# A change to a kernel

A Trainium2 kernel in raw Bass. Each change is traced through the code before it is run; then its result is given, and at the end why.

## The inputs

From the reference program:

~~~python
kernel_name = 'mk_decoder_postln_d2_seqx_r4_6bc367'
~~~

The reference program's inputs, by name, type and shape:

~~~text
x: float32 [4, 512, 256]
ctx_1024: float32 [4, 1024, 256]
L0_attn_norm_w: float32 [256]
L0_attn_Wq: float32 [256, 1024]
L0_attn_Wkv: float32 [256, 2048]
L0_attn_Wo: float32 [1024, 256]
L0_attn_q_gamma: float32 [16, 64]
L0_attn_k_gamma: float32 [16, 64]
L0_xattn_x1: float32 [1024, 256]
L0_xattn_W1: float32 [256, 256]
L0_xattn_b1: float32 [256]
L0_xattn_W2: float32 [256, 256]
L0_xattn_b2: float32 [256]
L0_xattn_W3: float32 [256, 256]
L0_xattn_b3: float32 [256]
L0_ffn_router_w: float32 [256, 8]
L0_ffn_w1: float32 [8, 256, 1024]
L0_ffn_b1: float32 [8, 1024]
L0_ffn_w2: float32 [8, 1024, 256]
L0_ffn_b2: float32 [8, 256]
L0_ffn_gamma: float32 [8, 256]
L0_ffn_beta: float32 [8, 256]
L1_attn_Wq: float32 [256, 256]
L1_attn_Wk: float32 [256, 256]
L1_attn_Wv: float32 [256, 256]
L1_attn_Wc: float32 [256, 256]
L1_attn_terrace_mix: float32 [64]
L1_attn_index_decays: float32 [16, 64]
L1_attn_mega_decays: float32 [16]
L1_xattn_ln_gamma: float32 [256]
L1_xattn_ln_beta: float32 [256]
L1_xattn_w_q: float32 [256, 1024]
L1_xattn_w_kv: float32 [256, 2048]
L1_xattn_w_out: float32 [1024, 256]
L1_xattn_b_out: float32 [256]
L1_xattn_gate: float32 [1]
L1_ffn_rW1: float32 [256, 512]
L1_ffn_rb1: float32 [512]
L1_ffn_rW2: float32 [512, 4]
L1_ffn_rb2: float32 [4]
L1_ffn_We1: float32 [4, 256, 1024]
L1_ffn_be1: float32 [4, 1024]
L1_ffn_We2: float32 [4, 1024, 256]
L1_ffn_be2: float32 [4, 256]
~~~

## The kernel

This version passes the check below. Parts that the changes do not touch are left out, as marked.

~~~python
from contextlib import ExitStack
import concourse.bass as bass
from concourse import mybir
F32 = mybir.dt.float32
F32R = mybir.dt.float32r
BF16 = mybir.dt.bfloat16
ALU = mybir.AluOpType
ACT = mybir.ActivationFunctionType
AX = mybir.AxisListType
P = 128
B = 4
L = 512
# ... lines 13 to 15 left out
SC = 1024
LN_EPS = 1e-5
SLOTS = 23 * 256
ds = bass.ds
class Shared:
    def after_wait(self, engine):
        engine.sem_inc(self.passed[engine.engine], 1)
# ... lines 23 to 53 left out
class Norm:
    def __init__(self, nc, c, name):
# ... lines 56 to 63 left out
        self.ve_ready = nc.alloc_semaphore(f"{name}_ve_ready")
# ... lines 65 to 86 left out
def l0_attention(nc, g, x, norm_w, wq, wkv, wo, q_gamma_t, k_gamma_t):
# ... lines 88 to 91 left out
    with ExitStack() as c:
        def sb(name, shape, dt=F32):
            return c.enter_context(nc.sbuf_tensor("a0_" + name, shape, dt))
        def sem(name):
            return nc.alloc_semaphore("a0_" + name)
# ... lines 97 to 117 left out
        E = sb("E", [P, 4, TC, L])
        es1 = sb("es1", [P, 2, L])
        es = sb("es", [P, 4, L])
# ... lines 121 to 132 left out
        o_ready, den_ready = sem("o_ready"), sem("den_ready")
# ... lines 134 to 137 left out
        def _(sp):
            for kc in range(KC):
                rows = slice(kc * P, kc * P + P)
                sp.dma_start(w_qkv[:, kc, 0, :], wq[rows, :]).then_inc(w_loaded, 16)
                sp.dma_start(w_qkv[:, kc, 1:3, :], wkv[rows, :].rearrange("p (s n) -> p s n", s=2)).then_inc(w_loaded, 16)
# ... lines 143 to 148 left out
        def _(pool):
# ... lines 150 to 156 left out
            with pool.Fori(0, B) as b:
# ... lines 158 to 164 left out
                def key_sums(p, h):
# ... lines 166 to 169 left out
                    e = E[:, n % 4, :, :]
                    pool.tensor_tensor(es1[:, :, :], e[:, 0:2, :], e[:, 2:4, :], ALU.add).then_inc(es1_ready, 1)
                    pool.wait_ge(es1_ready, b * H + n + 1)
                    pool.tensor_tensor(es[:, n % 4, :], es1[:, 0, :], es1[:, 1, :], ALU.add).then_inc(es_ready, 1)
# ... lines 174 to 184 left out
        def _(act):
# ... lines 186 to 199 left out
            with act.Fori(0, B) as b:
# ... lines 201 to 203 left out
                def keep_raw(p, chunks):
                    for t in chunks:
                        act.wait_ge(proj_ready, b * TC * NP + TC * p + t + 1)
                        if t == 0 and p >= 4:
                            act.wait_ge(o_ready, b * NP + p - 3)
# ... lines 209 to 219 left out
                def exps(p, h):
                    n = 2 * p + h
                    if n >= 4:
                        act.wait_ge(o_ready, b * NP + p - 1)
                        act.wait_ge(es_ready, b * H + n - 3)
                    for k in range(TC):
                        act.wait_ge(s_ready, b * H * TC + n * TC + k + 1)
                        act.activation(E[:, n % 4, k, :], bank[:, k % 2, :], ACT.Tanh, scale=1.0 / CLAMP).then_inc(tanh_ready, 1)
# ... lines 228 to 232 left out
                    act.activation(E[:, n % 4, :, :], E[:, n % 4, :, :], ACT.Exp, scale=CLAMP * DH ** -0.5).then_inc(e_ready, 1)
# ... lines 234 to 243 left out
        def _(dve):
# ... lines 245 to 249 left out
            dve.sem_inc(ln.banks_free, TC)
# ... lines 251 to 256 left out
            with dve.Fori(0, B) as b:
# ... lines 258 to 282 left out
                def normalise(p):
# ... lines 284 to 288 left out
                    dve.wait_ge(o_ready, b * NP + p + 1)
# ... lines 290 to 310 left out
                dve.sem_inc(ln.banks_free, TC)
# ... lines 312 to 316 left out
        def _(pe):
            with pe.Fori(0, B) as b:
# ... lines 319 to 355 left out
                def values(p, chunks):
                    for k in chunks:
                        for h in range(2):
# ... lines 359 to 363 left out
                            i = pe.matmul(bank[DH * h:DH * h + DH, 6, :], raw[:, p % 4, k, 2 * P + DH * h:2 * P + DH * h + DH],
                                          E[:, n % 4, k, :], start=(k == 0), stop=(k == TC - 1))
                    if k == TC - 1:
                        i.then_inc(o_ready, 1)
                def denominators(p):
# ... lines 369 to 371 left out
                    for h in range(2):
                        i = pe.matmul(bank[DH * h:DH * h + DH, 7, :], g.ones[:, :], es[:, (2 * p + h) % 4, :],
# ... lines 374 to 400 left out
def l0_cross_attention(nc, g, ctx_rows, x1_t, w1_t, b1, w2_t, b2, w3_t, b3):
# ... lines 402 to 404 left out
    with ExitStack() as c:
        def sb(name, shape, dt=F32):
            return c.enter_context(nc.sbuf_tensor("c0_" + name, shape, dt))
        def sem(name):
            return nc.alloc_semaphore("c0_" + name)
        ctx = sb("ctx", [P, B * NS, D])
        x1T = sb("x1T", [P, KC, SC])
        w1, w2, w3 = sb("w1", [P, KC, D]), sb("w2", [P, KC, D]), sb("w3", [P, KC, D])
# ... lines 413 to 420 left out
        E = sb("E", [P, 2, SC])
# ... lines 422 to 438 left out
        def _(sp):
            sp.dma_start(w1[:, :, :], w1_t.rearrange("(k p) n -> p k n", p=P)).then_inc(w_loaded, 16)
            sp.dma_start(x1T[:, :, :], x1_t.rearrange("(k p) n -> p k n", p=P)).then_inc(w_loaded, 16)
            sp.dma_start(w2[:, :, :], w2_t.rearrange("(k p) n -> p k n", p=P)).then_inc(w_loaded, 16)
# ... lines 443 to 454 left out
        def _(act):
            act.dma_start(bias[:, 0, :], b1).then_inc(small_loaded, 16)
            act.dma_start(bias[:, 1, :], b2).then_inc(small_loaded, 16)
            act.dma_start(b3row[:, :], b3.partition_broadcast(P)).then_inc(small_loaded, 16)
# ... lines 459 to 464 left out
            with act.Fori(0, B) as b:
# ... lines 466 to 468 left out
                def exps(t):
# ... lines 470 to 473 left out
                    act.activation(E[:, t % 2, :], s, ACT.Exp, bias=nm[:, t:t + 1], scale=SCALE,
# ... lines 475 to 497 left out
        def _(dve):
            dve.sem_inc(ln.banks_free, TC)
            dve.tensor_copy(xs[:, :, :], X[:, 0:TC, :]).then_inc(xs_ready, 1)
            with dve.Fori(0, B) as b:
# ... lines 502 to 531 left out
                dve.sem_inc(ln.banks_free, TC)
                dve.tensor_copy(xs[:, :, :], X[:, ds((b + 1) % B * TC, TC), :]).then_inc(xs_ready, 1)
# ... lines 534 to 536 left out
        def _(pe):
# ... lines 538 to 546 left out
            with pe.Fori(0, B) as b:
# ... lines 548 to 562 left out
                def turn(t):
                    pe.wait_ge(e_ready, b * TC + t + 1)
                    for half in range(2):
                        if t >= 1:
                            pe.wait_ge(et1_kept if half else et0_kept, b * TC + t)
                        for k in range(4):
                            s = (4 * half + k) * P
                            i = pe.transpose(bank[:, 4 + half, k * P:k * P + P], E[:, t % 2, s:s + P], ident[:, :])
# ... lines 571 to 598 left out
                for e in range(KC):
                    for kc in range(KC):
                        i = pe.matmul(bank[:, e, :], w2[:, kc, e * P:e * P + P], v5T[:, kc, :],
# ... lines 602 to 611 left out
FC = FF // P
BLOCK = 256
BC = BLOCK // P
def most_blocks(experts):
    return (2 * B * L + experts * (BLOCK - 1)) // BLOCK
class Routing:
    def __init__(self, nc, c, name, experts):
# ... lines 619 to 621 left out
        self.block_expert = c.enter_context(nc.sbuf_tensor(f"{name}_block_expert", [P, self.blocks], mybir.dt.int32))
class TopTwo:
    def __init__(self, nc, c, name):
# ... lines 625 to 628 left out
        self.expert = c.enter_context(nc.sbuf_tensor(f"{name}_expert", [P, 8], mybir.dt.int32))
# ... lines 630 to 636 left out
    def number_experts(self, pool):
        pool.iota(self.expert[:, :], pattern=[[1, 8]], base=0, channel_multiplier=0).then_inc(self.numbered, 1)
    def find(self, dve):
# ... lines 640 to 647 left out
        dve.tensor_copy(self.expert_f[:, :], self.expert[:, :]).then_inc(self.index_ready, 1)
# ... lines 649 to 652 left out
class Slots:
    def __init__(self, nc, c, name, experts, routing):
        def sb(n, shape, dt=F32):
            return c.enter_context(nc.sbuf_tensor(f"{name}_{n}", shape, dt))
        self.experts, self.routing = experts, routing
        NB = routing.blocks
        self.chosen = sb("chosen", [P, NT, 8])
        self.before = sb("before", [P, P])
        self.all = sb("all", [P, P])
        self.cum = sb("cum", [P, NT + 1, 8])
        self.number = sb("number", [P, NB], mybir.dt.int32)
        self.number_f = sb("number_f", [P, NB])
# ... lines 665 to 669 left out
        self.past = sb("past", [P, NB, 8])
        self.expert_of = sb("expert_of", [P, NB])
# ... lines 672 to 678 left out
    def constants(self, pool):
        pool.memset(self.all[:, :], 1.0).then_inc(self.made, 1)
        pool.memset(self.before[:, :], 1.0).then_inc(self.made, 1)
        pool.iota(self.number[:, :], pattern=[[1, self.routing.blocks]], base=0, channel_multiplier=0).then_inc(self.made, 1)
# ... lines 683 to 692 left out
    def assign(self, g, dve, top):
        NB, steps = self.routing.blocks, [0]
# ... lines 695 to 705 left out
        before = g.bank[:, 3, 0:P].rearrange("p (n e) -> p n e", e=8)
# ... lines 707 to 717 left out
        step(dve.tensor_tensor(self.past[:, :, :], self.number_f[:, :, None].to_broadcast([P, NB, 8]),
                               self.end[:, None, :].to_broadcast([P, NB, 8]), ALU.is_ge))
        step(dve.tensor_reduce(self.expert_of[:, :], self.past[:, :, :], AX.X, ALU.add))
        step(dve.tensor_scalar(self.routing.block_expert[:, :], self.expert_of[:, :], float(self.experts - 1), None, ALU.min))
# ... lines 722 to 726 left out
        step(dve.tensor_copy(self.routing.slot[:, :, :], self.slot_f[:, :, :]))
class TurnX:
# ... lines 729 to 734 left out
    def copy(self, g, dve, b):
        dve.tensor_copy(self.xs[:, :, :], g.X[:, ds(b % B * TC, TC), :]).then_inc(self.xs_ready, 1)
# ... lines 737 to 746 left out
def l0_router(nc, g, routing, router_w):
    E = 8
    with ExitStack() as c:
        def sb(name, shape, dt=F32):
            return c.enter_context(nc.sbuf_tensor("r0_" + name, shape, dt))
        def sem(name):
            return nc.alloc_semaphore("r0_" + name)
        w = sb("w", [P, KC, E])
        diff, weight = sb("diff", [P, NT, 1]), routing.weight
        den = sb("den", [P, NT, 1])
        turn, top = TurnX(nc, c, "r0"), TopTwo(nc, c, "r0_top")
        slots = Slots(nc, c, "r0_slots", E, routing)
# ... lines 759 to 774 left out
        def _(pe):
            pe.wait_ge(w_loaded, 16)
            with pe.Fori(0, B) as b:
# ... lines 778 to 780 left out
                for t in range(TC):
                    for kc in range(KC):
                        i = pe.matmul(g.bank[:, 2, t * E:t * E + E], turn.xTb[:, kc, t * P:t * P + P], w[:, kc, :],
# ... lines 784 to 787 left out
        def _(dve):
            dve.sem_inc(logits_kept, 1)
            turn.copy(g, dve, 0)
            with dve.Fori(0, B) as b:
# ... lines 792 to 794 left out
                dve.tensor_copy(top.score[:, ds(b * TC, TC), :],
                                g.bank[:, 2, 0:TC * E].rearrange("p (t e) -> p t e", e=E)).then_inc(logits_kept, 1)
# ... lines 797 to 807 left out
def l1_router(nc, g, routing, rw1, rb1, rw2, rb2):
    E, RC = 4, 4
    with ExitStack() as c:
        def sb(name, shape, dt=F32):
            return c.enter_context(nc.sbuf_tensor("r1_" + name, shape, dt))
        def sem(name):
            return nc.alloc_semaphore("r1_" + name)
        w1 = sb("w1", [P, KC, RC * P])
        b1 = sb("b1", [P, RC])
        w2 = sb("w2", [P, RC, E])
        b2row = sb("b2row", [P, E])
        rh = sb("rh", [P, RC, L])
        logits = sb("logits", [P, NT, E])
        mx, sub, ex = sb("mx", [P, NT]), sb("sub", [P, NT, E]), sb("ex", [P, NT, E])
        sums, rsum = sb("sums", [P, NT]), sb("rsum", [P, NT])
        turn, top = TurnX(nc, c, "r1"), TopTwo(nc, c, "r1_top")
        slots = Slots(nc, c, "r1_slots", E, routing)
        w_loaded, h_ready, rh_ready = sem("w_loaded"), sem("h_ready"), sem("rh_ready")
        logits_ready, logits_kept, padded = sem("logits_ready"), sem("logits_kept"), sem("padded")
        step_ready, exp_ready = sem("step_ready"), sem("exp_ready")
        block = c.enter_context(nc.Block())
        @block.sync
        def _(sp):
            sp.dma_start(w1[:, :, :], rw1.rearrange("(k p) n -> p k n", p=P)).then_inc(w_loaded, 16)
            sp.dma_start(w2[:, :, :], rw2.rearrange("(k p) e -> p k e", p=P)).then_inc(w_loaded, 16)
            sp.dma_start(b1[:, :], rb1).then_inc(w_loaded, 16)
            sp.dma_start(b2row[:, :], rb2.partition_broadcast(P)).then_inc(w_loaded, 16)
            sp.wait_ge(w_loaded, 64)
        @block.gpsimd
        def _(pool):
            top.number_experts(pool)
            pool.memset(top.score[:, :, :], -1.0).then_inc(padded, 1)
            slots.constants(pool)
        @block.scalar
        def _(act):
            act.wait_ge(w_loaded, 64)
            with act.Fori(0, B) as b:
                for r in range(RC):
                    if r == 0:
                        act.wait_ge(logits_kept, b + 1)
                    act.wait_ge(h_ready, b * RC + r + 1)
                    act.activation(rh[:, r, :], g.bank[:, 4 + r, :], ACT.Gelu, bias=b1[:, r:r + 1]).then_inc(rh_ready, 1)
            act.wait_ge(step_ready, 2)
            act.activation(ex[:, :, :], sub[:, :, :], ACT.Exp).then_inc(exp_ready, 1)
        @block.tensor
        def _(pe):
            pe.wait_ge(w_loaded, 64)
            with pe.Fori(0, B) as b:
                turn.turn(g, pe, b)
                pe.wait_ge(turn.xTb_ready, b * KC + KC)
                pe.wait_ge(logits_kept, b + 1)
                for r in range(RC):
                    for kc in range(KC):
                        i = pe.matmul(g.bank[:, 4 + r, :], w1[:, kc, r * P:r * P + P], turn.xTb[:, kc, :],
                                      start=(kc == 0), stop=(kc == KC - 1))
                    i.then_inc(h_ready, 1)
                pe.wait_ge(rh_ready, b * RC + RC)
                for t in range(TC):
                    for r in range(RC):
                        i = pe.matmul(g.bank[:, 2, t * E:t * E + E], rh[:, r, t * P:t * P + P], w2[:, r, :],
                                      start=(r == 0), stop=(r == RC - 1))
                i.then_inc(logits_ready, 1)
            slots.count(g, pe)
        @block.vector
        def _(dve):
            dve.sem_inc(logits_kept, 1)
            turn.copy(g, dve, 0)
            dve.wait_ge(w_loaded, 64)
            with dve.Fori(0, B) as b:
                turn.take(g, dve, b)
                turn.copy(g, dve, b + 1)
                dve.wait_ge(logits_ready, b + 1)
                dve.tensor_tensor(logits[:, ds(b * TC, TC), :], g.bank[:, 2, 0:TC * E].rearrange("p (t e) -> p t e", e=E),
                                  b2row[:, None, :].to_broadcast([P, TC, E]), ALU.add).then_inc(logits_kept, 1)
            dve.wait_ge(logits_kept, B + 1)
            dve.tensor_reduce(mx[:, :], logits[:, :, :], AX.X, ALU.max).then_inc(step_ready, 1)
            dve.wait_ge(step_ready, 1)
            dve.tensor_tensor(sub[:, :, :], logits[:, :, :], mx[:, :, None].to_broadcast([P, NT, E]), ALU.subtract).then_inc(step_ready, 1)
            dve.wait_ge(exp_ready, 1)
            dve.tensor_reduce(sums[:, :], ex[:, :, :], AX.X, ALU.add).then_inc(step_ready, 1)
            dve.wait_ge(step_ready, 3)
            dve.reciprocal(rsum[:, :], sums[:, :]).then_inc(step_ready, 1)
            dve.wait_ge(step_ready, 4)
            dve.wait_ge(padded, 1)
            dve.tensor_tensor(top.score[:, :, 0:E], ex[:, :, :], rsum[:, :, None].to_broadcast([P, NT, E]), ALU.mult).then_inc(step_ready, 1)
            dve.wait_ge(step_ready, 5)
            top.find(dve)
            for k in range(2):
                dve.tensor_copy(routing.weight[:, k, :, :], top.top[:, :, k:k + 1]).then_inc(step_ready, 1)
            dve.wait_ge(step_ready, 7)
            slots.assign(g, dve, top)
def experts(nc, g, name, E, routing, w1, b1, w2, b2, gamma=None, beta=None, eps=None, out=None):
    X, bank = g.X, g.bank
# ... lines 901 to 907 stand in the diff
        def sb(n, shape, dt=F32):
            return c.enter_context(nc.sbuf_tensor(f"{name}_{n}", shape, dt))
        def sem(n):
            return nc.alloc_semaphore(f"{name}_{n}")
        w1s = sb("w1s", [P, KC, FF])
        w1h = sb("w1h", [P, 2, KC, FF], F32R)
        w1l = sb("w1l", [P, 2, KC, FF], F32R)
        w2s = sb("w2s", [P, 2, FC, D])
        b1s = sb("b1s", [P, 2, FC])
        row = sb("row", [P, 2, rows, D])
        xs = sb("xs", [P, 2, BC, D])
        xTh = sb("xTh", [P, 2, KC, BLOCK], F32R)
        xTl = sb("xTl", [P, 2, KC, BLOCK], F32R)
        hT = sb("hT", [P, FC, BLOCK])
        xb = sb("xb", [P, BC, D])
        r, z = sb("r", [P, BC, D]), sb("z", [P, BC, D])
        o = sb("o", [P, 2, BC, D])
        st, mv = sb("st", [P, BC, 6]), sb("mv", [P, BC, 2])
        ve, rstd = sb("ve", [P, BC]), sb("rstd", [P, BC])
        fetched = sb("fetched", [P, NT, 2, D])
        first = sb("first", [P, TC, D])
        wb = sb("wb", [P, 2, TC])
# ... lines 930 to 937 stand in the diff
        h_ready, hT_ready = sem("h_ready"), sem("hT_ready")
        out_ready, out_taken = sem("out_ready"), sem("out_taken")
        xb_ready, st_ready, mv_ready = sem("xb_ready"), sem("st_ready"), sem("mv_ready")
        ve_ready, rstd_ready, z_ready, o_ready = sem("ve_ready"), sem("rstd_ready"), sem("z_ready"), sem("o_ready")
        results_fetched = [sem(f"results_fetched_{b}") for b in range(B)]
        batch_fetched, wb_ready, first_ready = sem("batch_fetched"), sem("wb_ready"), sem("first_ready")
        block = c.enter_context(nc.Block())
        def h_bank(f):
            return bank[:, (0, 1, 3)[f % 3], 0:BLOCK]
        def each_block(engine, body):
            assert NB % 2 == 1
            with engine.Fori(0, NB // 2) as pair:
                body(pair, 0, False)
                body(pair, 1, False)
            body(NB // 2, 0, True)
        def at(pair, u, per_block, extra):
            return pair * (2 * per_block) + (u * per_block + extra)
        @block.sync
        def _(sp):
            def store(pair, u):
                sp.wait_ge(o_ready, at(pair, u, BC, BC))
                sp.dma_start(result_slots[:, ds(pair * (2 * BC) + u * BC, BC), :], o[:, u, :, :]).then_inc(stored[u], 16)
            def load_rows(pair, u):
                sp.dma_start(xs[:, u, :, :], row_slots[:, ds(pair * (2 * BC) + u * BC, BC), :]).then_inc(x_loaded[u], 16)
# ... lines 962 to 976 stand in the diff
            load_rows(0, 0)
            load_rows(0, 1)
            with sp.Fori(1, NB // 2) as pair:
# ... lines 980 to 999 stand in the diff
                    sp.dma_start(out[b].rearrange("(t p) d -> p t d", p=P), X[:, b * TC:b * TC + TC, :]).then_inc(out_stored, 16)
                sp.wait_ge(out_stored, 16 * B)
        @block.scalar
        def _(act):
            def high_w1(pair, u):
                act.wait_ge(w1_loaded, at(pair, u, 16, 16))
# ... lines 1006 to 1012 stand in the diff
                if not last:
                    high_w1(pair + u, 1 - u)
            each_block(act, body)
        @block.tensor
        def _(pe):
            def turn(pair, u):
                pe.wait_ge(x_loaded[u], pair * 16 + 16)
                for kc in range(KC):
                    for t in range(BC):
                        i = pe.transpose(bank[:, 2, kc * BLOCK + t * P:kc * BLOCK + t * P + P],
                                         xs[:, u, t, kc * P:kc * P + P], g.ident[:, :])
                i.then_inc(turned, 1)
            turn(0, 0)
            def body(pair, u, last):
                pe.wait_ge(w1l_ready, at(pair, u, 1, 1))
                pe.wait_ge(xT_ready, at(pair, u, 1, 1))
                for f in range(FC):
                    if f >= 3:
                        pe.wait_ge(hT_ready, at(pair, u, FC, f - 2))
                    for kc in range(KC):
                        for n, (w, x) in enumerate(((w1l, xTh), (w1h, xTl), (w1h, xTh))):
                            i = pe.matmul(h_bank(f), w[:, u, kc, f * P:f * P + P], x[:, u, kc, :],
# ... lines 1035 to 1041 stand in the diff
                    pe.wait_ge(hT_ready, at(pair, u, FC, f + 1))
                    for t in range(BC):
                        i = pe.matmul(bank[:, 4 + 2 * u + t, 0:D], hT[:, f, t * P:t * P + P], w2s[:, u, f, :],
# ... lines 1045 to 1051 stand in the diff
            pool.wait_ge(g.slots_zeroed, 16)
            for n in range(NT):
                for k in range(2):
                    pool.indirect_dma_start(g.x_slots[0:NB * BLOCK, :], bass.IndirectOffsetOnAxis(ap=routing.slot[:, k, n:n + 1], axis=0),
# ... lines 1056 to 1062 stand in the diff
                    pool.tensor_tensor(xb[:, t, :], xs[:, u, t, :], row[:, u, 0, :], ALU.add).then_inc(xb_ready, 1)
                pool.wait_ge(mv_ready, at(pair, u, BC, BC))
                g.after_wait(pool)
                pool.tensor_scalar(ve[:, :], mv[:, :, 1], eps, 0.0, ALU.add, ALU.add).then_inc(ve_ready, 1)
                pool.wait_ge(ve_ready, at(pair, u, 1, 1))
                pool.tensor_tensor(rstd[:, :], ve[:, :], g.neg_half[:, 0:BC], ALU.pow).then_inc(rstd_ready, 1)
            if normed:
                each_block(pool, body)
            for u in range(2):
                pool.wait_ge(stored[u], 16 + 16 * (NB // 2 + 1 - u))
            for b in range(B):
                for t in range(TC):
                    for k in range(2):
                        n = b * TC + t
                        pool.indirect_dma_start(fetched[:, n, k, :], None, g.y_slots[0:NB * BLOCK, :],
                                                bass.IndirectOffsetOnAxis(ap=routing.slot[:, k, n:n + 1], axis=0)).then_inc(results_fetched[b], 16)
                if b >= 1:
                    pool.wait_ge(results_fetched[b - 1], 16 * 2 * TC)
                    pool.sem_inc(batch_fetched, 1)
                    ln.rstd(g, pool, b - 1)
            pool.wait_ge(results_fetched[B - 1], 16 * 2 * TC)
            pool.sem_inc(batch_fetched, 1)
            ln.rstd(g, pool, B - 1)
        @block.vector
# ... lines 1087 to 1093 stand in the diff
                high = xTh[:, u, :, :].rearrange("p k n -> p (k n)")
                dve.tensor_copy(high, bank[:, 2, :]).then_inc(xTh_ready, 1)
                dve.wait_ge(xTh_ready, at(pair, u, 1, 1))
                dve.tensor_tensor(xTl[:, u, :, :].rearrange("p k n -> p (k n)"), bank[:, 2, :], high.bitcast(F32),
                                  ALU.subtract).then_inc(xT_ready, 1)
            def low_w1(pair, u):
                dve.wait_ge(w1h_ready, at(pair, u, 1, 1))
                dve.tensor_tensor(w1l[:, u, :, :], w1s[:, :, :], w1h[:, u, :, :].bitcast(F32), ALU.subtract).then_inc(w1l_ready, 1)
            low_w1(0, 0)
            take_xT(0, 0)
            def body(pair, u, last):
# ... lines 1105 to 1111 stand in the diff
                    dve.wait_ge(out_ready, at(pair, u, BC, t + 1))
                    if normed:
                        dve.wait_ge(xb_ready, at(pair, u, BC, t + 1))
                        dve.tensor_tensor(r[:, t, :], bank[:, 4 + 2 * u + t, 0:D], xb[:, t, :], ALU.add).then_inc(out_taken, 1)
                    else:
                        dve.tensor_tensor(o[:, u, t, :], bank[:, 4 + 2 * u + t, 0:D], row[:, u, 0, :], ALU.add).then_inc(o_ready, 1)
                if not normed:
                    dve.wait_ge(o_ready, at(pair, u, BC, BC))
                    dve.sem_inc(out_taken, BC)
                else:
                    for t in range(BC):
                        dve.wait_ge(out_taken, at(pair, u, BC, 2 * BC + t + 1))
                        dve.bn_stats(st[:, t, :], r[:, t, :]).then_inc(st_ready, 1)
                    for t in range(BC):
                        dve.wait_ge(st_ready, at(pair, u, BC, t + 1))
                        g.after_wait(dve)
                        dve.bn_aggr(mv[:, t, :], st[:, t, :]).then_inc(mv_ready, 1)
                    for t in range(BC):
                        dve.wait_ge(mv_ready, at(pair, u, BC, t + 1))
                        dve.scalar_tensor_tensor(out=z[:, t, :], in0=r[:, t, :], scalar=mv[:, t, 0:1], in1=row[:, u, 1, :],
                                                 op0=ALU.subtract, op1=ALU.mult).then_inc(z_ready, 1)
                    dve.wait_ge(rstd_ready, at(pair, u, 1, 1))
                    dve.wait_ge(stored[u], pair * 16 + 16)
                    for t in range(BC):
                        dve.wait_ge(z_ready, at(pair, u, BC, t + 1))
# ... lines 1137 to 1143 stand in the diff
                dve.wait_ge(wb_ready, b + 1)
                dve.wait_ge(batch_fetched, b + 1)
                for t in range(TC):
                    dve.scalar_tensor_tensor(out=first[:, t, :], in0=fetched[:, b * TC + t, 0, :], scalar=wb[:, 0, t:t + 1],
                                             in1=X[:, b * TC + t, :], op0=ALU.mult, op1=ALU.add).then_inc(first_ready, 1)
                for t in range(TC):
                    dve.wait_ge(first_ready, b * TC + t + 1)
                    dve.scalar_tensor_tensor(out=ln.t[:, t, :], in0=fetched[:, b * TC + t, 1, :], scalar=wb[:, 1, t:t + 1],
                                             in1=first[:, t, :], op0=ALU.mult, op1=ALU.add).then_inc(ln.sum_ready, 1)
                ln.stats(g, dve, b)
                ln.apply(dve, lambda t: X[:, b * TC + t, :], b)
                dve.wait_ge(ln.x_ready, b * TC + TC)
def l0_ffn(nc, g, router_w, w1, b1, w2, b2, gamma, beta):
    with ExitStack() as c:
        routing = Routing(nc, c, "m0", 8)
        l0_router(nc, g, routing, router_w)
        experts(nc, g, "e0", 8, routing, w1, b1, w2, b2, gamma, beta, 1e-6)
def l1_ffn(nc, g, rw1, rb1, rw2, rb2, w1, b1, w2, b2, out):
    with ExitStack() as c:
        routing = Routing(nc, c, "m1", 4)
        l1_router(nc, g, routing, rw1, rb1, rw2, rb2)
        experts(nc, g, "e1", 4, routing, w1, b1, w2, b2, out=out)
def l1_attention(nc, g, w_qkv_t, w_c_t, mix2, index_decays_t2, mega_decays):
    H, DH, SEG = 16, 16, 64
    NR = L // SEG
    HQ = H // 4
    NG = HQ * TC
    NOISE_EPS = 1e-5
    MASKED = -1e30
    X, ident, bank = g.X, g.ident, g.bank
    with ExitStack() as c:
        def sb(name, shape, dt=F32):
            return c.enter_context(nc.sbuf_tensor("t1_" + name, shape, dt))
        def sem(name):
            return nc.alloc_semaphore("t1_" + name)
        w_qkv = sb("w_qkv", [P, KC, 3 * D])
        w_c = sb("w_c", [P, KC, D])
        ident_b = sb("ident_b", [P, P], BF16)
        mask = sb("mask", [P, 2 * P], BF16)
        in_half = sb("in_half", [P, 2])
        mix = sb("mix", [P, 4])
        dec, dec_e = sb("dec", [P, H]), sb("dec_e", [P, H])
        mega = sb("mega", [P, H])
        pw = sb("pw", [P, H, NR])
        RC = sb("RC", [P, TC, H, NR])
        xs = sb("xs", [P, TC, D])
        xT = sb("xT", [P, KC, L])
        raw = sb("raw", [P, TC, 3 * D + DH])
        q4 = sb("q4", [P, 2, H, 4, DH], F32R)
        k4 = sb("k4", [P, 2, H, 4, DH], F32R)
        qm = sb("qm", [P, 2, H, 2, DH])
        QT = sb("QT", [P, H // 2, L], F32R)
        KZ = sb("KZ", [P, H // 2, 2, L], F32R)
        QMT = sb("QMT", [P, TC, HQ, P])
        E = sb("E", [P, 2, 4, L])
        Et = sb("Et", [P, 2, 4, 2 * P])
        EtT = sb("EtT", [P, 2, 4, 2, P])
        nmax, nmax_t = sb("nmax", [P, 2, 4]), sb("nmax_t", [P, 2, 4])
        sums, rsum = sb("sums", [P, 2, 4]), sb("rsum", [P, 2, 4])
        sums_t, rsum_t, ct = sb("sums_t", [P, HQ, TC, 4]), sb("rsum_t", [P, TC, 4]), sb("ct", [P, TC, 4])
        R = sb("R", [P, 2, 4, 32])
        wn = sb("wn", [P, HQ, L])
        wsum, wse, rws = sb("wsum", [P, HQ]), sb("wse", [P, HQ]), sb("rws", [P, HQ])
        wm = wn
        wT = sb("wT", [P, HQ, TC, 4, NR])
        A = sb("A", [P, 2, TC, 4, NR, DH])
        BD = sb("BD", [P, TC, HQ, 4, DH])
        oq = sb("oq", [P, L])
        kvs = sb("kvs", [P, 2, TC, 32])
        y = sb("y", [P, TC, D])
        yT = sb("yT", [P, KC, L])
        ln = Norm(nc, c, "t1_ln")
        y2 = ln.t
        w_loaded, wc_loaded = sem("w_loaded"), sem("wc_loaded")
        small_loaded, zeroed = sem("small_loaded"), sem("zeroed")
        mask_step, mask_ready = sem("mask_step"), sem("mask_ready")
        half_ready, kz_zeroed = sem("half_ready"), sem("kz_zeroed")
        c_exp, c_step, c_ready = sem("c_exp"), sem("c_step"), sem("c_ready")
        xs_ready, xtp_ready, xT_ready = sem("xs_ready"), sem("xtp_ready"), sem("xT_ready")
        proj_ready, raw_ready = sem("proj_ready"), sem("raw_ready")
# ... lines 1224 to 1239 left out
        yt2_ready, yT_ready, out_ready = sem("yt2_ready"), sem("yT_ready"), sem("out_ready")
# ... lines 1241 to 1288 left out
        def _(act):
            for half in range(2):
                rows = slice(64 * half, 64 * half + 64)
                act.dma_start(mix[rows, 0:1], mix2).then_inc(small_loaded, 16)
                act.dma_start(dec[rows, :], index_decays_t2).then_inc(small_loaded, 16)
            act.dma_start(mega[:, :], mega_decays.partition_broadcast(P)).then_inc(small_loaded, 16)
# ... lines 1295 to 1298 left out
            with act.Fori(0, B) as b:
# ... lines 1300 to 1326 left out
                for n in range(NG):
# ... lines 1328 to 1332 left out
                    for pair in range(2):
                        for h in (2 * pair, 2 * pair + 1):
# ... lines 1335 to 1339 left out
                            act.activation(E[:, n % 2, h, 0:keys], bank[:, u % 2, 0:keys], ACT.Exp,
# ... lines 1341 to 1363 left out
        def _(dve):
            dve.sem_inc(ln.banks_free, TC)
# ... lines 1366 to 1371 left out
            for half in range(2):
                rows = slice(64 * half, 64 * half + 64)
                dve.memset(in_half[rows, half:half + 1], 1.0).then_inc(half_ready, 1)
                dve.memset(in_half[rows, 1 - half:2 - half], 0.0).then_inc(half_ready, 1)
                dve.memset(KZ[rows, :, 1 - half, :].bitcast(F32), 0.0).then_inc(kz_zeroed, 1)
# ... lines 1377 to 1388 left out
            for r in range(NR - 1):
                i, half = divmod(r, 2)
                rows = slice(64 * half, 64 * half + 64)
                dve.tensor_tensor(RC[rows, i, :, r + 1:NR], pw[rows, :, 0:NR - 1 - r],
                                  dec_e[rows, :, None].to_broadcast([64, H, NR - 1 - r]), ALU.mult).then_inc(c_ready, 1)
            dve.wait_ge(c_ready, NR - 1)
            with dve.Fori(0, B) as b:
# ... lines 1396 to 1410 left out
                def keep_turned(t):
                    for j in (2, 3):
                        n = 5 * t + j
                        dve.wait_ge(turn_ready, b * 5 * TC + n + 1)
                        for half in range(2):
                            rows = slice(64 * half, 64 * half + 64)
                            src = bank[rows, 4 + n % 4, :].rearrange("p (a n) -> p a n", a=4)
                            dve.tensor_copy(KZ[rows, 4 * (j - 2):4 * (j - 2) + 4, half, t * P:t * P + P], src).then_inc(kept_dve, 1)
# ... lines 1419 to 1488 left out
                def keep_kv(hq):
# ... lines 1490 to 1492 left out
                    for h in range(4):
                        rows = slice(32 * h, 32 * h + 32)
                        dve.tensor_copy(BD[rows, :, hq, h, :], kvs[rows, hq % 2, :, 0:DH]).then_inc(BD_ready, 1)
# ... lines 1496 to 1512 left out
                for t in range(TC):
                    dve.wait_ge(out_ready, b * TC + t + 1)
                    dve.tensor_tensor(ln.t[:, t, :], bank[:, t, 0:D], xs[:, t, :], ALU.add).then_inc(ln.sum_ready, 1)
                dve.wait_ge(ln.sum_ready, b * TC + TC)
                dve.sem_inc(ln.banks_free, TC)
                dve.tensor_copy(xs[:, :, :], X[:, ds((b + 1) % B * TC, TC), :]).then_inc(xs_ready, 1)
# ... lines 1519 to 1521 left out
        def _(pe):
            pe.wait_ge(w_loaded, 16)
            with pe.Fori(0, B) as b:
# ... lines 1525 to 1600 left out
                def weights(n):
# ... lines 1602 to 1606 left out
                    for h in range(4):
                        j = pe.matmul(bank[32 * h:32 * h + 32, 7, 0:keys], R[:, n % 2, h, :], E[:, n % 2, h, 0:keys],
# ... lines 1609 to 1690 left out
                for t in range(TC):
                    for kc in range(KC):
                        i = pe.matmul(bank[:, t, 0:D], yT[:, kc, t * P:t * P + P], w_c[:, kc, :], start=(kc == 0), stop=(kc == KC - 1))
                    i.then_inc(out_ready, 1)
def l1_cross_attention(nc, g, ctx_t, ln_gamma, ln_beta, w_q_d, w_kv_d, w_out_d, b_out, gate):
# ... lines 1696 to 1701 left out
    with ExitStack() as c:
        def sb(name, shape, dt=F32):
            return c.enter_context(nc.sbuf_tensor("c1_" + name, shape, dt))
        def sem(name):
            return nc.alloc_semaphore("c1_" + name)
# ... lines 1707 to 1721 left out
        E = sb("E", [P, 2, SC])
# ... lines 1723 to 1742 left out
        out_ready, minus_one_ready = sem("out_ready"), sem("minus_one_ready")
        block = c.enter_context(nc.Block())
        @block.sync
        def _(sp):
# ... lines 1747 to 1752 left out
            with sp.Fori(1, B) as b:
                sp.wait_ge(ctx_free, b)
                sp.dma_start(ctxT[:, :, :], ctx_t[ds(b, 1), :, :].rearrange("b (k p) n -> p (b k) n", p=P)).then_inc(ctx_loaded, 16)
# ... lines 1756 to 1780 left out
        def _(act):
            act.dma_start(gam_bet[:, 0, :], ln_gamma).then_inc(small_loaded, 16)
            act.dma_start(gam_bet[:, 1, :], ln_beta).then_inc(small_loaded, 16)
            act.dma_start(brow[:, :], b_out.partition_broadcast(P)).then_inc(small_loaded, 16)
            act.dma_start(gt[:, :], gate.partition_broadcast(P)).then_inc(small_loaded, 16)
            act.wait_ge(small_loaded, 64)
            act.activation(tg[:, :], gt[:, :], ACT.Tanh).then_inc(tg_ready, 1)
            with act.Fori(0, B) as b:
# ... lines 1789 to 1803 left out
                def exps(u):
# ... lines 1805 to 1810 left out
                    act.activation(E[:, u % 2, :], bank[:, 2 * (u % 2):2 * (u % 2) + 2, :].rearrange("p a n -> p (a n)"), ACT.Exp,
# ... lines 1812 to 1839 left out
        def _(dve):
# ... lines 1841 to 1843 left out
            dve.sem_inc(ln.banks_free, TC)
            with dve.Fori(0, B) as b:
# ... lines 1846 to 1903 left out
                for t in range(TC):
                    dve.wait_ge(out_ready, b * TC + t + 1)
# ... lines 1906 to 1908 left out
                dve.sem_inc(ln.banks_free, TC)
# ... lines 1910 to 1912 left out
        def _(pe):
            with pe.Fori(0, B) as b:
# ... lines 1915 to 1955 left out
                def turn(u):
                    pe.wait_ge(e_ready, b * NU + u + 1)
                    for half in range(2):
                        if u >= 1:
                            pe.wait_ge(et1_kept if half else et0_kept, b * NU + u)
                        for k in range(4):
                            col = (4 * half + k) * P
                            i = pe.transpose(bank[:, 4 + half, k * P:k * P + P], E[:, u % 2, col:col + P], ident[:, :])
# ... lines 1964 to 2004 left out
                pe.sem_inc(ctx_free, 1)
# ... lines 2006 to 2008 left out
                for t in range(TC):
                    for p in range(NP):
                        i = pe.matmul(bank[:, t, 0:D], oT[:, p, t * P:t * P + P], w_out[:, p, :], start=(p == 0), stop=(p == NP - 1))
                    i.then_inc(out_ready, 1)
# ... lines 2013 to 2068 left out
~~~

## The check

Each version is built for the chip and then run in the instruction-level simulator with its race detector on. The run must end, and the outputs must be finite and agree with the reference within bounds. A version can fail by a data race, a semaphore race, a deadlock, NaN or inf, wrong values, a read of memory that it has not written, or a refusal by the build. The simulator fills memory that was never written with NaN and refuses most reads of bytes that still belong to an earlier tile.

## Change 1, to the kernel above

~~~diff
--- before.py
+++ after.py
@@ -901,7 +901,6 @@
     NB = routing.blocks
     normed = gamma is not None
     rows = 3 if normed else 1
-    loads = 2 + rows
     row_slots = g.x_slots[0:NB * BLOCK, :].rearrange("(t p) d -> p t d", p=P)
     result_slots = g.y_slots[0:NB * BLOCK, :].rearrange("(t p) d -> p t d", p=P)
     with ExitStack() as c:
@@ -930,8 +929,10 @@
         ln = Norm(nc, c, name + "_ln")
         sent, out_stored = sem("sent"), sem("out_stored")
         x_loaded = [sem("x_loaded_even"), sem("x_loaded_odd")]
-        loaded = [sem("loaded_even"), sem("loaded_odd")]
-        free = [sem("free_even"), sem("free_odd")]
+        b1_loaded = [sem("b1_loaded_even"), sem("b1_loaded_odd")]
+        w2_loaded = [sem("w2_loaded_even"), sem("w2_loaded_odd")]
+        rows_loaded = [sem("rows_loaded_even"), sem("rows_loaded_odd")]
+        multiplied = [sem("multiplied_even"), sem("multiplied_odd")]
         stored = [sem("stored_even"), sem("stored_odd")]
         w1_loaded, w1h_ready, w1l_ready = sem("w1_loaded"), sem("w1h_ready"), sem("w1l_ready")
         turned, xTh_ready, xT_ready = sem("turned"), sem("xTh_ready"), sem("xT_ready")
@@ -962,15 +963,18 @@
             def load_w1(pair, u):
                 e = sp.value_load(routing.block_expert[0:1, ds(pair * 2 + u, 1)], min_val=0, max_val=E - 1)
                 sp.dma_start(w1s[:, :, :], w1[ds(e, 1)].rearrange("o (k p) n -> p (o k) n", p=P)).then_inc(w1_loaded, 16)
-            def load_weights(pair, u):
+            def load_w2(pair, u):
                 e = sp.value_load(routing.block_expert[0:1, ds(pair * 2 + u, 1)], min_val=0, max_val=E - 1)
-                sp.dma_start(b1s[:, u, :], b1[:, ds(e, 1), :].rearrange("p o f -> p (o f)")).then_inc(loaded[u], 16)
-                sp.dma_start(w2s[:, u, :, :], w2[ds(e, 1)].rearrange("o (k p) n -> p (o k) n", p=P)).then_inc(loaded[u], 16)
+                sp.dma_start(b1s[:, u, :], b1[:, ds(e, 1), :].rearrange("p o f -> p (o f)")).then_inc(b1_loaded[u], 16)
+                sp.dma_start(w2s[:, u, :, :], w2[ds(e, 1)].rearrange("o (k p) n -> p (o k) n", p=P)).then_inc(w2_loaded[u], 16)
+            def load_vectors(pair, u):
+                e = sp.value_load(routing.block_expert[0:1, ds(pair * 2 + u, 1)], min_val=0, max_val=E - 1)
                 for n, v in enumerate((b2, gamma, beta)[0:rows]):
-                    sp.dma_start(row[:, u, n, :], v[ds(e, 1)].rearrange("o d -> (o d)").partition_broadcast(P)).then_inc(loaded[u], 16)
+                    sp.dma_start(row[:, u, n, :], v[ds(e, 1)].rearrange("o d -> (o d)").partition_broadcast(P)).then_inc(rows_loaded[u], 16)
             load_w1(0, 0)
-            load_weights(0, 0)
-            load_weights(0, 1)
+            for u in range(2):
+                load_w2(0, u)
+                load_vectors(0, u)
             sp.wait_ge(w1l_ready, 1)
             load_w1(0, 1)
             sp.wait_ge(sent, 16 * 2 * NT)
@@ -980,20 +984,26 @@
                 for u in range(2):
                     sp.wait_ge(w1l_ready, at(pair, u, 1, 0))
                     load_w1(pair, u)
-                    sp.wait_ge(free[u], pair * 2 + 2)
+                    sp.wait_ge(multiplied[u], pair)
+                    load_w2(pair, u)
+                    sp.wait_ge(o_ready, at(pair - 1, u, BC, BC))
                     load_rows(pair, u)
-                    load_weights(pair, u)
+                    load_vectors(pair, u)
                     store(pair - 1, u)
             sp.wait_ge(w1l_ready, NB - 1)
             load_w1(NB // 2, 0)
-            sp.wait_ge(free[0], NB // 2 * 2 + 2)
+            sp.wait_ge(multiplied[0], NB // 2)
+            load_w2(NB // 2, 0)
+            sp.wait_ge(o_ready, at(NB // 2 - 1, 0, BC, BC))
             load_rows(NB // 2, 0)
-            load_weights(NB // 2, 0)
+            load_vectors(NB // 2, 0)
             for u in range(2):
                 store(NB // 2 - 1, u)
             store(NB // 2, 0)
             for u in range(2):
-                sp.wait_ge(loaded[u], 16 * loads * (NB // 2 + 1 - u))
+                sp.wait_ge(b1_loaded[u], 16 * (NB // 2 + 1 - u))
+                sp.wait_ge(w2_loaded[u], 16 * (NB // 2 + 1 - u))
+                sp.wait_ge(rows_loaded[u], 16 * rows * (NB // 2 + 1 - u))
             if out is not None:
                 for b in range(B):
                     sp.wait_ge(ln.x_ready, TC * b + TC)
@@ -1006,7 +1016,7 @@
                 act.activation(w1h[:, u, :, :], w1s[:, :, :], ACT.Copy).then_inc(w1h_ready, 1)
             high_w1(0, 0)
             def body(pair, u, last):
-                act.wait_ge(loaded[u], pair * (16 * loads) + 16 * loads)
+                act.wait_ge(b1_loaded[u], pair * 16 + 16)
                 for f in range(FC):
                     act.wait_ge(h_ready, at(pair, u, FC, f + 1))
                     act.activation(hT[:, f, :], h_bank(f), ACT.Gelu, bias=b1s[:, u, f:f + 1]).then_inc(hT_ready, 1)
@@ -1035,7 +1045,7 @@
                                           start=(kc == 0 and n == 0), stop=(kc == KC - 1 and n == 2))
                     i.then_inc(h_ready, 1)
                 pe.wait_ge(out_taken, at(pair, u, BC, BC))
-                pe.wait_ge(loaded[u], pair * (16 * loads) + 16 * loads)
+                pe.wait_ge(w2_loaded[u], pair * 16 + 16)
                 for f in range(FC):
                     if f == FC // 2 and not last:
                         turn(pair + u, 1 - u)
@@ -1045,7 +1055,7 @@
                                       start=(f == 0), stop=(f == FC - 1))
                         if f == FC - 1:
                             i.then_inc(out_ready, 1)
-                pe.sem_inc(free[u], 1)
+                pe.sem_inc(multiplied[u], 1)
             each_block(pe, body)
         @block.gpsimd
         def _(pool):
@@ -1056,7 +1066,7 @@
                                             X[:, n, :], None).then_inc(sent, 16)
             pool.wait_ge(sent, 16 * 2 * NT)
             def body(pair, u, last):
-                pool.wait_ge(loaded[u], pair * (16 * loads) + 16 * loads)
+                pool.wait_ge(rows_loaded[u], pair * (16 * rows) + 16 * rows)
                 pool.wait_ge(x_loaded[u], pair * 16 + 16)
                 pool.wait_ge(out_taken, at(pair, u, BC, 2 * BC))
                 for t in range(BC):
@@ -1087,7 +1097,6 @@
         def _(dve):
             dve.sem_inc(out_taken, 2 * BC)
             for u in range(2):
-                dve.sem_inc(free[u], 2)
                 dve.sem_inc(stored[u], 16)
             def take_xT(pair, u):
                 dve.wait_ge(turned, at(pair, u, 1, 1))
@@ -1105,7 +1114,7 @@
                 if not last:
                     low_w1(pair + u, 1 - u)
                     take_xT(pair + u, 1 - u)
-                dve.wait_ge(loaded[u], pair * (16 * loads) + 16 * loads)
+                dve.wait_ge(rows_loaded[u], pair * (16 * rows) + 16 * rows)
                 if not normed:
                     dve.wait_ge(stored[u], pair * 16 + 16)
                 for t in range(BC):
@@ -1137,7 +1146,6 @@
                         dve.scalar_tensor_tensor(out=o[:, u, t, :], in0=z[:, t, :], scalar=rstd[:, t:t + 1], in1=row[:, u, 2, :],
                                                  op0=ALU.mult, op1=ALU.add).then_inc(o_ready, 1)
                     dve.wait_ge(o_ready, at(pair, u, BC, BC))
-                dve.sem_inc(free[u], 1)
             each_block(dve, body)
             with dve.Fori(0, B) as b:
                 dve.tensor_copy(wb[:, :, :], routing.weight[:, :, ds(b * TC, TC), 0]).then_inc(wb_ready, 1)
~~~

### Trace

1. Hunks, in order.
   - `loads` is removed.
   - `loaded`/`free` become `b1_loaded`, `w2_loaded`, `rows_loaded`, `multiplied`, one of each per parity.
   - `load_weights` splits into `load_w2` (b1s, w2s) and `load_vectors` (row). The prologue calls both per parity.
   - The SP loop and tail wait on `multiplied[u]` before `load_w2`, and on `o_ready` before `load_rows`/`load_vectors`. The final waits are split three ways.
   - ACT waits on `b1_loaded`; PE waits on `w2_loaded` and increments `multiplied[u]`; Pool and DVE wait on `rows_loaded`.
   - DVE loses its initial `sem_inc(free[u], 2)` and its per-block `sem_inc(free[u], 1)`.

2. Load counts. `b1_loaded[u]` gains 16 per trip, and ACT waits `pair * 16 + 16`: 16 at pair 0, 32 at pair 1, `16 * (NB // 2) + 16` in the last body, which is even parity. `w2_loaded[u]` has the same counts for PE. `rows_loaded[u]` gains `16 * rows`: with rows = 3, 48 then 96; with rows = 1, 16 then 32. The final SP waits give even parity NB//2 + 1 loads and odd parity NB//2, as `NB // 2 + 1 - u` says. The counts agree.

3. Can two DMAs on one semaphore satisfy a wait early? For `b1_loaded[u]` and `w2_loaded[u]`, the trip-1 load follows `multiplied[u] >= 1`, after PE has passed its trip-0 `w2_loaded` wait. PE also waited `hT_ready` up to FC for that block, so ACT had passed its `b1_loaded` wait. Thus the trips do not mix. The three row DMAs share one semaphore, but every consumer waits for all `16 * rows`; the next trip's rows follow `o_ready` of the same parity, after Pool and DVE have passed their waits. This closes.

4. Are `xs` and `row` free when reloaded? SP waits `o_ready >= at(pair - 1, u, BC, BC)`. For pair 1, u 0 that is 2; u 1 gives 4; for pair 2, u 0, it is 6: exactly all outputs of block 2(pair-1)+u. In the normed call, `o` reads `row[:, u, 2, :]` itself, follows `z_ready` (row 1) on DVE, and its `r` followed `xb_ready` (Pool's read of xs and row 0). PE's transposes of xs ended before `turned`, which DVE awaited in `take_xT`. In the other call, `o` is the sum that reads row 0. Increments are attached to the DVE instructions themselves, so these reads are over. The tail value `at(NB // 2 - 1, 0, BC, BC)` names block NB-3, the last even one before it. This closes.

5. Is `b1s[:, u, :]` free when `load_w2(pair, u)` overwrites it? PE executes `pe.wait_ge(hT_ready, at(pair, u, FC, f + 1))` for f up to FC-1 before its `sem_inc(multiplied[u], 1)`. `hT_ready` is attached to each Gelu that reads b1s, so those reads have ended. This closes.

6. Is `w2s[:, u, :, :]` free then? The reads are `pe.matmul(bank[:, 4 + 2 * u + t, 0:D], hT[:, f, t * P:t * P + P], w2s[:, u, f, :], ...)`. After the f loop PE runs `pe.sem_inc(multiplied[u], 1)`. Between the last matmuls (f = FC-1, t = 0 and 1) and this increment stands no wait on `out_ready`: the last wait is `hT_ready` for f = FC-1, which precedes those matmuls. The increment is separate, not a `then_inc` on a matmul.
   The Trainium skill's PSUM page states that an increment on a trailing sequencer instruction is no completion signal: the sequencer waits only for earlier instructions to be dispatched, so the update can fire with the matmul in flight. Is `sem_inc` of that kind? The page counts semaphore operations among sequencer-only instructions. The kernel treats it so too: DVE waits `o_ready` before `sem_inc(out_taken, BC)`, and waits `ln.sum_ready` before `sem_inc(ln.banks_free, TC)`.

7. Did the former version depend on this increment? It waited `free[u] >= pair * 2 + 2`. The initial 2, plus one from PE and one from DVE per block, made both needed. DVE's came after `o_ready` of the block, hence after `out_ready` on the last matmuls. That ordered the w2s reads, and PE's own increment was redundant. The change drops DVE's part for w2s.

8. Could some other wait of SP order it? Take pair 1, u 0. SP passes `w1l_ready >= 2`, issues `load_w1(1, 0)`, waits `multiplied[0] >= 1`, then starts `load_w2(1, 0)` into `w2s[:, 0]`. `w1l_ready` 2 comes from `low_w1` of block 1, which DVE performs in body 0 before its `out_ready` wait: it says nothing of block 0's last matmuls. The new `o_ready` wait for block 0 stands after `load_w2`, too late. For u 1, the preceding `o_ready >= 2` covers block 0, while the reads at issue are block 1's in `w2s[:, 1]`. At a middle pair 5, u 0: `w1l_ready >= 10` covers `low_w1` of block 9 in body 8, again before block 8's `out_ready`; the `o_ready` wait of pair 5's predecessor is for block 7. The tail has the same gap with block NB-3. In the load, the b1s DMA goes first, but nothing waits on it before the w2s DMA, so it gives no order. The `value_load` costs time but is no ordering either.
   So the DMA write of `w2s[:, u, FC-1, :]` and PE's matmul reads of it are unordered, in both calls of `experts`.

9. Deadlock. At pair 1, SP needs block 0's multiplication, which needs prologue loads only. DVE of block 2 waits `stored[0] >= 32`, fed by `store(0, 0)`, which SP issues after block 0's `o_ready` and does not block on completion. No cycle appears. All `free` users are gone in the printed lines.

10. Semaphores: each `experts` call allocates four more. The other allocations are partly left out, so the total cannot be formed. No SBUF buffer grew. The third `value_load` per trip reads the same written `block_expert` entry; register release is not shown.

11. Weighing: the counts, the rows, xs and b1s are sound. The fault met first is in step 8, at the first trip of SP's loop in `e0`: w2s is overwritten on a PE increment not tied to the end of the matmuls that read it. The detector works on ordering, so timing need not expose it. The forecast is a data race on w2s. The remaining doubt is whether the simulator takes a PE `sem_inc` as following earlier matmuls' completion.

Verdict before the run: it fails with a data race (chance of passing: 17 in 100).

### Result

The version failed with a data race.

~~~text
RaceCondition: Single-core race (core 0)
WRITE(e0_w2s) without proper synchronization with prior op READ(e0_w2s) which is PE instruction #2320, but this WRITE is only synchronized with PE instructions through #2318. The current op is SDMA packets on HWDGE queue of SP (qSPDynamicHW) engines 0,1,2,3,4,5,6,7,8,9,10,11,12,13,14,15 (#30 on engine 0).
Prior Instruction I-3663 :  PE Matmult out=[dt.float32@bank_set+2560:[[4096, 128], [1, 256]]] in=[dt.float32@e0_w2s_set:[[4096, 128], [1, 256]], dt.float32@e0_hT_set+128:[[2048, 128], [1, 128]]] start_tensor_calc=True stop_tensor_calc=False tile_size=(128, 128) tile_position=(0, 0) 
Current Instruction I-3283 :  SP DMACopy out=[dt.float32@e0_w2s_set:[[4096, 128], [256, 8], [1, 256]], R64[SP_bcreg0_lo:SP_bcreg0_hi]] in=[dt.float32@in_19_dram_set:R[SP_tmp_3281][[256, 128], [32768, 8], [1, 256]], R64[SP_bcreg0_lo:SP_bcreg0_hi]] queue=qSPDynamicHW mode=Copy oob_is_err=True cce_op=AluOpType.bypass single_packet=False ant_dge_precooked=True  update:S[e0_w2_loaded_even]+=16
~~~

## Trying a fix

Steps 6 and 8 found it. Offset 2560 is bank 5: `PE instruction #2320` reads `w2s[:, 0, 0, :]` for t = 1, and SP's `load_w2` overwrites it. `multiplied` orders no matmul; SP must wait on `out_ready`, attached to each block's last matmuls.

~~~diff
--- before.py
+++ after.py
@@ -933,5 +933,4 @@
         w2_loaded = [sem("w2_loaded_even"), sem("w2_loaded_odd")]
         rows_loaded = [sem("rows_loaded_even"), sem("rows_loaded_odd")]
-        multiplied = [sem("multiplied_even"), sem("multiplied_odd")]
         stored = [sem("stored_even"), sem("stored_odd")]
         w1_loaded, w1h_ready, w1l_ready = sem("w1_loaded"), sem("w1h_ready"), sem("w1l_ready")
@@ -985,5 +984,5 @@
                     sp.wait_ge(w1l_ready, at(pair, u, 1, 0))
                     load_w1(pair, u)
-                    sp.wait_ge(multiplied[u], pair)
+                    sp.wait_ge(out_ready, at(pair - 1, u, BC, BC))
                     load_w2(pair, u)
                     sp.wait_ge(o_ready, at(pair - 1, u, BC, BC))
@@ -993,5 +992,5 @@
             sp.wait_ge(w1l_ready, NB - 1)
             load_w1(NB // 2, 0)
-            sp.wait_ge(multiplied[0], NB // 2)
+            sp.wait_ge(out_ready, at(NB // 2 - 1, 0, BC, BC))
             load_w2(NB // 2, 0)
             sp.wait_ge(o_ready, at(NB // 2 - 1, 0, BC, BC))
@@ -1056,5 +1055,4 @@
                         if f == FC - 1:
                             i.then_inc(out_ready, 1)
-                pe.sem_inc(multiplied[u], 1)
             each_block(pe, body)
         @block.gpsimd
~~~

`out_ready` gains BC = 2 per block, so SP waits for 2, 4, 6 and so on, exactly through block 2(pair-1)+u; the tail names block NB-3. Matmuls end in order, so both w2s and, through `hT_ready`, b1s are free. PE needs only earlier loads, so no cycle arises, and two semaphores go. The remaining risk is a second race, hidden so far, on the rows or xs, whose order now rests on `o_ready`. Chance of passing: 88 in 100.

The patched version passed the check.

The run confirms that the race on `w2s` is gone and that no second one was hidden on the rows or xs; the patched version was not run on a chip. It cures the fault and keeps the split, though b1s needs only `hT_ready`. "orders no matmul" is too wide: `hT_ready` waits precede that increment, so it followed the block's h matmuls. "SP must wait on `out_ready`" is too strict: a PE wait on `out_ready` before its `sem_inc`, or SP's own wait on `o_ready` placed before `load_w2`, would order the reads as well. `pe.sem_inc(ctx_free, 1)` deserves the same look; the lines before it are left out.

## Why change 1 failed

The deciding rule is from the PSUM page of the Trainium skill: a trailing sequencer increment can fire once the earlier instructions are dispatched, before they complete. Matmuls finish in order, so a count attached to the last ones covers all of them. By it a chip may lose weights still being read, though the overlap is not run there. Before the change, DVE's increment of `free[u]`, made after `o_ready` and therefore after `out_ready`, protected these lines.

The trace in hindsight. The cause was found. Steps 6 to 8 decided it. The result settles the doubt left in step 11: the checker does not take this `sem_inc` as following the matmuls' completion. Step 8 names "`w2s[:, u, FC-1, :]`" as the racing part; the read reported is of f = 0, so the unordered range is wider than that slice, because even the earlier matmuls lack a completion that SP waits on. Step 10's semaphore total and register release rested on left-out lines.

To carry over. When a combined release semaphore is split by consumer, check that each remaining increment is attached to the last instruction reading the buffer or to one sure to complete after it, or stands behind a wait or an explicit drain that implies that instruction's completion, or that another wait of the overwriting engine covers the reads; a PE `sem_inc` behind matmuls does not by itself show that they have finished.
